# Windowed attention and feed-forward between two mixture-of-experts layers

A Trainium2 kernel in raw Bass, and a series of changes to it. Each change is traced through the code, then its result is given.

The kernel carries 2048 rows, in 16 tiles of 128, through a mixture-of-experts layer, windowed attention, a feed-forward layer and a second mixture-of-experts layer. Each layer gives each engine that it uses its own instruction stream, and semaphores alone order the streams. In the shared expert, step k multiplies into the PSUM banks `pG[k % 2]` and `pU[k % 2]`, the scalar engine takes the Silu into one half of `sg`, and the vector engine forms the product in `aT`; `up_done`, `silu_done` and `a_ready` count these three parts. Routing sorts the rows through DRAM by indirect DMA, and the results are gathered back the same way. Attention walks one sorted timeline of events on all engines, with scores, masked row maxima, transposed scores, exponentials and value products in turn.

## The inputs

The reference program's inputs, by name, type and shape:

~~~text
L0_attn_x: float32 [1, 2048, 128]
L0_attn_norm1_w: float32 [128]
L0_attn_norm1_b: float32 [128]
L0_attn_norm2_w: float32 [128]
L0_attn_norm2_b: float32 [128]
L0_attn_wq: float32 [128, 128]
L0_attn_wk: float32 [128, 128]
L0_attn_wv: float32 [128, 128]
L0_attn_wo: float32 [128, 128]
L0_attn_w1: float32 [512, 128]
L0_attn_b1: float32 [512]
L0_attn_w2: float32 [128, 512]
L0_attn_b2: float32 [128]
L0_attn_ls1: float32 [128]
L0_attn_ls2: float32 [128]
L0_ffn_Wr: float32 [128, 8]
L0_ffn_Wu: float32 [7, 128, 512]
L0_ffn_Wg: float32 [7, 128, 512]
L0_ffn_Wd: float32 [7, 512, 128]
L0_ffn_Wu_s: float32 [128, 512]
L0_ffn_Wg_s: float32 [128, 512]
L0_ffn_Wd_s: float32 [512, 128]
~~~

## The kernel

This version passes the check below. Parts that the changes do not touch are left out, as marked.

~~~python
import numpy as np
import concourse.bass as bass
from concourse import mybir
from contextlib import ExitStack
fp32 = mybir.dt.float32
bf16 = mybir.dt.bfloat16
u32 = mybir.dt.uint32
i32 = mybir.dt.int32
ALU = mybir.AluOpType
ACT = mybir.ActivationFunctionType
AX = mybir.AxisListType
P = 128
D = 128
SEQ = 2048
NT = SEQ // P
CH = 4
NCH = NT // CH
HID = 512
HC = HID // P
NE = 8
NX = NE - 1
NS = (SEQ + NX * (P - 1)) // P
PAST = NS * P
EPS = 1e-5
HEADS = 16
HD = D // HEADS
WINDOW = 125
NEG = -1e30
class Chain:
    def __init__(self, eng, sem):
        self.eng, self.sem, self.n = eng, sem, 0
    def mark(self, ins):
# ... lines 33 to 35 left out
    def link(self, ins):
        self.eng.wait_ge(self.sem, self.mark(ins))
class Consts:
    IDENT = 0
    BEFORE = IDENT + P
    IOTA8 = BEFORE + P
    KTILE = IOTA8 + NE
    ITILE = KTILE + NT
    HALF = ITILE + NS * (NX - 1)
    WIDTH = HALF + NT
def const_tables():
# ... lines 47 to 57 left out
    sign = np.where(np.arange(HD) < HD // 2, -1.0, 1.0)
    cos = np.repeat(np.cos(ang).T, HEADS, axis=0).astype(np.float32)
    sin = np.repeat((np.sin(ang) * sign).T, HEADS, axis=0).astype(np.float32)
    q, k = np.arange(P)[:, None], np.arange(2 * P)[None, :] - P
    ok = (q - k >= 0) & (q - k < WINDOW)
    mask = np.where(ok, 0.0, NEG).astype(np.float32)
    masks = np.concatenate([mask, mask[:, :P].T, mask[:, P:].T], axis=1)
    return c, cos, sin, masks
class SharedExpert:
    def __init__(self, nc, ctx, tag, W, hT, x_sb, lo, hi, pU, pG, pY, sg):
        def sem(name):
            return ctx.enter_context(nc.semaphore(f"{tag}_shared_{name}"))
        self.W, self.hT, self.x_sb, self.pU, self.pG, self.pY, self.sg = W, hT, x_sb, pU, pG, pY, sg
        self.lo, self.n, self.steps = lo, hi - lo, (hi - lo) * HC
        self.bufs = min(2, hi - lo)
        self.aT = ctx.enter_context(nc.sbuf_tensor(f"{tag}_shared_aT", [P, self.bufs * HC, 512], fp32))
        self.up_done = sem("up_done")
        self.silu_done = sem("silu_done")
        self.a_ready = sem("a_ready")
        self.down_done = sem("down_done")
        self.added = sem("added")
    def rows(self, c):
        return slice(512 * (self.lo + c), 512 * (self.lo + c) + 512)
    def pe_up(self, pe, k):
        c, j = divmod(k, HC)
        if k >= 2:
            pe.wait_ge(self.a_ready, k - 1)
        pe.matmul(self.pG[k % 2], self.W.Wgs[:, P * j:P * j + P], self.hT[:, self.rows(c)], start=True, stop=True)
        pe.matmul(self.pU[k % 2], self.W.Wus[:, P * j:P * j + P], self.hT[:, self.rows(c)], start=True,
                  stop=True).then_inc(self.up_done, 1)
    def pe_down(self, pe, c):
        pe.wait_ge(self.a_ready, HC * c + HC)
        if c >= 1:
            pe.wait_ge(self.added, c)
        b = HC * (c % self.bufs)
        for t in range(CH):
            for j in range(HC):
                last = pe.matmul(self.pY[:, P * t:P * t + P], self.aT[:, b + j, P * t:P * t + P], self.W.Wds[:, j, :],
                                 start=j == 0, stop=j == HC - 1)
        last.then_inc(self.down_done, 1)
    def act_silu(self, act, k):
        act.wait_ge(self.up_done, k + 1)
        if k >= 2:
            act.wait_ge(self.a_ready, k - 1)
        act.activation(self.sg[:, k % 2, :], self.pG[k % 2], ACT.Silu).then_inc(self.silu_done, 1)
    def dve_mult(self, dve, k):
        c, j = divmod(k, HC)
        dve.wait_ge(self.silu_done, k + 1)
        if c >= self.bufs:
            dve.wait_ge(self.down_done, c - self.bufs + 1)
        dve.tensor_tensor(self.aT[:, HC * (c % self.bufs) + j, :], self.pU[k % 2], self.sg[:, k % 2, :], ALU.mult
                          ).then_inc(self.a_ready, 1)
    def dve_add(self, dve, c):
        dve.wait_ge(self.down_done, c + 1)
        x = self.x_sb[:, CH * (self.lo + c):CH * (self.lo + c) + CH, :]
        dve.scalar_tensor_tensor(x, self.pY.rearrange("p (t d) -> p t d", d=D), 0.5, x, ALU.mult, ALU.add
                                 ).then_inc(self.added, 1)
FRONT = 2
FRONT_STEPS = HC * FRONT + 2
BACK = NCH - 1
GATHERED_AHEAD = 1
def gather_results(pool, C, z, gathered, g):
    for t in range(CH * g, CH * g + CH):
        pool.indirect_dma_start(z[:, t, :], None, C.ys_dram,
                                bass.IndirectOffsetOnAxis(C.get_at[:, t:t + 1], 0)).then_inc(gathered[g], 16)
def moe(nc, C, W, x_sb, z, tag, x_in, x_out):
    first = x_in is not None
    NORM_FROM = 0 if first else NCH - 1
    ctx = ExitStack()
    with ctx:
        def sb(name, shape, dt=fp32):
            return ctx.enter_context(nc.sbuf_tensor(f"{tag}_{name}", shape, dt))
        def sem(name):
            return ctx.enter_context(nc.semaphore(f"{tag}_{name}"))
        bank = [ctx.enter_context(nc.psum_tensor(f"{tag}_bank{k}", [P, 512], fp32)) for k in range(8)]
# ... lines 133 to 199 left out
        def _(sp):
            if first:
                for g in range(NCH):
                    sp.dma_start(x_sb[:, CH * g:CH * g + CH, :],
                                 x_in.rearrange("(t p) d -> p t d", p=P)[:, CH * g:CH * g + CH, :]
                                 ).then_inc(s_x[g], 16)
                C.load_moe_weights(sp)
                C.load_block_weights(sp)
            sp.wait_ge(s_scat, 16 * NT)
            for k, (lo, hi) in enumerate(load_parts):
                sp.dma_start(xs[:, lo:hi, :], hs_rows[:, lo:hi, :]).then_inc(s_xs[k], 16)
            for i in range(NS):
                sp.wait_ge(e_y, i + 1)
                sp.dma_start(ys_rows[:, i, :], ys[:, i % 4, :]).then_inc(s_ys[i % 4], 16)
            if not first:
                out_rows = x_out.rearrange("(t p) d -> p t d", p=P)
                for g in range(NCH):
                    sp.wait_ge(combined, CH * (g + 1))
                    sp.dma_start(out_rows[:, CH * g:CH * g + CH, :], x_sb[:, CH * g:CH * g + CH, :]
                                 ).then_inc(s_out, 16)
                sp.wait_ge(s_out, 16 * NCH)
        @block.gpsimd
        def _(pool):
            pool.wait_ge(C.s_const, 16)
            for g in range(NORM_FROM, NCH):
                pool.wait_ge(s_vareps, g - NORM_FROM + 1)
                pool.tensor_tensor(rstd[:, CH * g:CH * g + CH], mv[:, CH * g:CH * g + CH, 1],
                                   C.c[:, Consts.HALF:Consts.HALF + CH], ALU.pow).then_inc(s_rstd, 1)
            if first:
                pool.wait_ge(C.s_zeroed, 16 * 2)
            pool.wait_ge(s_put_at, 1)
            for t in range(NT):
                pool.indirect_dma_start(C.hs_dram, bass.IndirectOffsetOnAxis(put_at[:, t:t + 1], 0),
                                        h[:, t, :], None).then_inc(s_scat, 16)
            for k in range(4):
                pool.wait_ge(s_ys[k], 16 * len(range(k, NS, 4)))
            for g in range(GATHERED_AHEAD if first else NCH):
                gather_results(pool, C, z, gathered, g)
        @block.scalar
        def _(act):
            if first:
                C.load_consts(act)
            def evac_hT(n):
                g = NORM_FROM + n
                act.wait_ge(s_tr, n + 1)
                act.activation(hT[:, 512 * g:512 * g + 512], [pX, pAT][g % 2][:, :], ACT.Copy).then_inc(s_hT, 1)
            for n in range(NCH - NORM_FROM):
                evac_hT(n)
            act.wait_ge(s_ex_in, 1)
            act.activation(ex[:, :, :], lg[:, :, :], ACT.Exp).then_inc(s_ex, 1)
            for k in range(FRONT_STEPS):
                shared.act_silu(act, k)
            def evac_xsT(i):
                act.wait_ge(e_tr, i + 1)
                act.activation(xsT[:, i % 2, :], pX[:, 0:P], ACT.Copy).then_inc(e_xsT, 1)
            def store_y(i):
                act.wait_ge(e_dn, i + 1)
# ... lines 257 to 261 left out
            for i in range(NS):
# ... lines 263 to 265 left out
                else:
                    act.wait_ge(shared.a_ready, FRONT_STEPS)
                act.activation(sg[:, i % 2, :], pG[i % 2][:, :], ACT.Silu).then_inc(e_silu, 1)
                if i >= 2:
# ... lines 270 to 278 left out
        def _(dve):
# ... lines 280 to 284 left out
            def statistics(g):
# ... lines 286 to 293 left out
                dve.tensor_scalar(mv[:, CH * g:CH * g + CH, 1], mv[:, CH * g:CH * g + CH, 1], EPS, None,
                                  ALU.add).then_inc(s_vareps, 1)
            def normalize(g):
                dve.wait_ge(s_rstd, g - NORM_FROM + 1)
                for t in range(CH * g, CH * g + CH):
                    dve.tensor_scalar(h[:, t, :], x_sb[:, t, :], mv[:, t, 0:1], rstd[:, t:t + 1],
                                      ALU.subtract, ALU.mult).then_inc(s_h, 1)
            statistics(NORM_FROM)
            for g in range(NORM_FROM, NCH):
# ... lines 303 to 308 left out
            dve.tensor_tensor(lg[:, :, :], plog, top[:, :].unsqueeze(2).to_broadcast([P, NT, NE]),
                              ALU.subtract).then_inc(s_ex_in, 1)
            dve.wait_ge(s_ex_in, 1)
            ch.link(dve.tensor_scalar(cnt[:, :, :].rearrange("p e t -> p (e t)"),
# ... lines 313 to 319 left out
            dve.tensor_tensor(onehot[:, 0:NT, :], iota, top[:, :].unsqueeze(2).to_broadcast([P, NT, NE]),
                              ALU.is_equal).then_inc(s_oh, 1)
            dve.wait_ge(s_ex, 1)
            ch.link(dve.tensor_reduce(prob[:, :], ex[:, :, :], AX.X, ALU.add))
            ch.link(dve.reciprocal(prob[:, :], prob[:, :]))
            shared.dve_mult(dve, 0)
            ranks = pR[:, 256:256 + (NT + 1) * NE].rearrange("p (t e) -> p t e", e=NE)
            dve.wait_ge(s_rank, 1)
            ch.link(dve.tensor_copy(tiles[:, :], ranks[:, NT, :]))
            ch.link(dve.tensor_tensor(cnt[:, :, :], tiles[:, :].unsqueeze(2).to_broadcast([P, NE, NT]),
                                      C.c[:, Consts.KTILE:Consts.KTILE + NT].unsqueeze(1).to_broadcast([P, NE, NT]),
                                      ALU.is_gt))
            ch.link(dve.tensor_reduce(tiles[:, :], cnt[:, :, :], AX.X, ALU.add))
# ... lines 333 to 341 left out
            ch.link(dve.tensor_scalar(get_at[:, :], slot[:, :], float(PAST), None, ALU.min))
            ch.link(dve.tensor_tensor(past[:, :, :],
                                      C.c[0:1, Consts.ITILE:Consts.HALF].rearrange("p (i e) -> p i e", e=NX - 1),
                                      ends[0:1, 0:NX - 1].unsqueeze(1).to_broadcast([1, NS, NX - 1]), ALU.is_ge))
            ch.link(dve.tensor_reduce(eidf[:, :], past[:, :, :], AX.X, ALU.add))
            dve.tensor_copy(eid[:, :], eidf[:, :]).then_inc(s_eid, 1)
            for k in range(1, FRONT_STEPS):
                shared.dve_mult(dve, k)
                if k % HC == 2 and k > HC:
                    shared.dve_add(dve, k // HC - 1)
            shared.dve_add(dve, FRONT - 1)
            def evac_eT(i):
                dve.wait_ge(e_at, i + 1)
# ... lines 355 to 362 left out
            def combine(g):
                dve.wait_ge(gathered[g], 16 * CH)
                dve.wait_ge(shared.added, g + 1)
                for t in range(CH * g, CH * g + CH):
                    dve.scalar_tensor_tensor(x_sb[:, t, :], z[:, t, :], prob[:, t:t + 1], x_sb[:, t, :],
                                             ALU.mult, ALU.add).then_inc(combined, 1)
            for k in range(FRONT_STEPS, shared.steps):
                shared.dve_mult(dve, k)
# ... lines 371 to 381 left out
        def _(pe):
            ident = C.c[:, Consts.IDENT:Consts.IDENT + P]
            if first:
                pe.wait_ge(C.s_const, 16)
                pe.wait_ge(C.s_bits, 3)
            def turn(n):
                g = NORM_FROM + n
                pe.wait_ge(s_h, CH * n + CH)
                if n >= 2:
                    pe.wait_ge(s_hT, n - 1)
                for j in range(CH):
                    last = pe.transpose([pX, pAT][g % 2][:, P * j:P * j + P], h[:, CH * g + j, :], ident)
                last.then_inc(s_tr, 1)
            def logits(g):
                if g >= NORM_FROM:
                    pe.wait_ge(s_hT, g - NORM_FROM + 1)
                for t in range(CH * g, CH * g + CH):
                    last = pe.matmul(pR[:, NE * t:NE * t + NE], hT[:, P * t:P * t + P], W.Wr[:, :],
                                     start=True, stop=True)
                if g == NCH - 1:
                    last.then_inc(s_lg, 1)
            if first:
                turn(0)
                turn(1)
                pe.wait_ge(C.s_w[0], 16)
                logits(0)
                turn(2)
                logits(1)
                turn(3)
            else:
                logits(0)
                logits(1)
                turn(0)
            logits(2)
            logits(3)
            if first:
                pe.wait_ge(C.s_w[1], 16 * 3)
            shared.pe_up(pe, 0)
            def rank():
                pe.wait_ge(s_oh, 1)
                R = pR[:, 256:256 + (NT + 1) * NE]
                pe.matmul(R, C.before[:, :], onehot[:, :, :].rearrange("p t e -> p (t e)"), start=True, stop=False)
                for s in range(NT):
                    last = pe.matmul(R[:, NE * (s + 1):].rearrange("p (t e) -> p t e", e=NE), C.ones[:, :],
                                     onehot[:, s, :].unsqueeze(1).to_broadcast([P, NT - s, NE]),
                                     start=False, stop=s == NT - 1)
                last.then_inc(s_rank, 1)
            rank()
            for k in range(1, FRONT_STEPS):
                shared.pe_up(pe, k)
                if k % HC == 1 and k > HC:
                    shared.pe_down(pe, k // HC - 1)
            def expert_transpose(i):
                for k, (lo, hi) in enumerate(load_parts):
                    if i == lo:
                        pe.wait_ge(s_xs[k], 16)
                if i >= 1:
                    pe.wait_ge(e_xsT, i)
                pe.transpose(pX[:, 0:P], xs[:, i, :], ident).then_inc(e_tr, 1)
# ... lines 441 to 445 left out
            def expert_up(i):
# ... lines 447 to 450 left out
                else:
                    pe.wait_ge(shared.a_ready, FRONT_STEPS - 1 + i)
                pe.matmul(pG[i % 2][:, :], xsT[:, i % 2, :], W.Wg[:, bass.ds(e * HID, HID)], start=True, stop=True)
                pe.matmul(pU[i % 2][:, :], xsT[:, i % 2, :], W.Wu[:, bass.ds(e * HID, HID)], start=True,
                          stop=True).then_inc(e_up, 1)
            def expert_aT(i):
                pe.wait_ge(e_a, i + 1)
# ... lines 458 to 494 left out
            shared.pe_down(pe, shared.n - 1)
def layer_norm(dve, ch, src, stats, mv, dst, s_var, s_rstd, rstd, lo, hi, nth, s_done=None):
    for t in range(lo, hi):
        last = dve.bn_stats(stats[:, t, :], src[:, t, :])
# ... lines 499 to 501 left out
    ch.link(last)
    dve.tensor_scalar(mv[:, lo:hi, 1], mv[:, lo:hi, 1], EPS, None, ALU.add).then_inc(s_var, 1)
    dve.wait_ge(s_rstd, nth + 1)
    for t in range(lo, hi):
# ... lines 506 to 509 left out
    if s_done is None:
        ch.link(last)
SH = 2
SPT = HEADS // SH
NK = NT * SPT
LAG = 16
VALUES_AFTER = 2
MAX_AT, V_AT = 10.5, 16.0
OUT_AT = (-1, 2, 3)
NORM2_AT = (5.0, 7.0, 9.5)
NORM_AT = (-14, -10, -7)
TURN_AT = (0, 0.2, 2.5, 2.5)
PROJ_AT = ((6, 7, 14, 15), (1.5, 2.5, 7, 8), (6, 7, 14, 15), (6, 7, 14, 15))
SPLIT_AT = ((9.2, 17.2, 0), (4.7, 10.2, 0), (9.2, 17.2, 0), (9.2, 17.2, 0))
MROW = HD * 6
Q_PARTS = (0, 0, 1, 1, 0, 2)
K_PARTS = (0, 1, 0, 1, 2, 0)
def attention_timeline():
    ev = []
    for k in range(NK):
        ev.append((k, 0, ("scores", k)))
        ev.append((k + LAG, 1, ("turned", k)))
        ev.append((k + LAG + VALUES_AFTER, 2, ("values", k)))
    for t in range(NT):
        k = SPT * t
        ev.append((k + 9, 0, ("max_split", t)))
        ev.append((k + MAX_AT, 3, ("max_turn", t)))
        ev.append((k + MAX_AT + 0.2, 3, ("max_rows", t)))
        ev.append((k + V_AT, 3, ("v", t)))
        done = k + LAG + VALUES_AFTER + SPT
        for s in range(3):
            ev.append((done + OUT_AT[s], 3, ("out", t, s)))
        if t % CH == CH - 1 and t < NT - 1:
            c = t // CH
            for s in range(2):
                ev.append((done + NORM2_AT[s], 3, ("norm", c, 3 + s)))
            ev.append((done + NORM2_AT[2], 3, ("turn2", c)))
    for c in range(NCH):
        base = SPT * CH * (c - 1)
        for s in range(3):
            ev.append((base + (NORM_AT[s] if c else s - 3), 3, ("norm", c, s)))
        ev.append((base + TURN_AT[c], 3, ("turn", c)))
        for s, at in enumerate(PROJ_AT[c]):
            ev.append((base + at, 3, ("proj", c, s)))
        for which in range(2):
            at, pace = SPLIT_AT[c][which], SPLIT_AT[c][2]
            for i in range(5):
                ev.append((base + at + pace * i, 3, ("split", c, which, i)))
            ready = base + at + 5 * pace + 1
            free = base + LAG + 1 + SPT * which
            ev.append((max(ready, free) if c else base + 27 - 0.1 * which, 3, ("stack", c, which)))
    ev.sort(key=lambda e: e[:2])
    return [e[2] for e in ev]
def attention(nc, A, C, W, x_sb, z):
    ctx = ExitStack()
    with ctx:
        def sb(name, shape, dt=fp32):
            return ctx.enter_context(nc.sbuf_tensor(f"att_{name}", shape, dt))
        def sem(name):
            return ctx.enter_context(nc.semaphore(f"att_{name}"))
        pS = [ctx.enter_context(nc.psum_tensor(f"att_scores{k}", [P, SH, 2 * P], fp32)) for k in range(3)]
        pT = [ctx.enter_context(nc.psum_tensor(f"att_turned{k}", [P, SH, 2, P], fp32)) for k in range(3)]
        pO = ctx.enter_context(nc.psum_tensor("att_out", [P, 512], fp32))
        pM = ctx.enter_context(nc.psum_tensor("att_jobs", [P, 512], fp32))
# ... lines 574 to 615 left out
        s_S = sem("scores_done")
        s_max = sem("max_ready")
        s_ms = sem("max_parts_ready")
        s_mr = [sem(f"max_rows_ready{k}") for k in range(2)]
        s_T = sem("turned_done")
        s_exp = sem("exp_done")
        s_PV = sem("values_done")
        s_oe = sem("out_copied")
        timeline = attention_timeline()
        in_pM = ("max_turn", "v", "out", "turn", "proj", "turn2")
        job = {e: n for n, e in enumerate(e for e in timeline if e[0] in in_pM)}
        splits = {e: n for n, e in enumerate(e for e in timeline if e[0] == "split")}
        first = timeline.index(("scores", 0))
        early, main = timeline[:first], timeline[first:]
        STACKED = 16 * len(Q_PARTS)
        def split_part(eng, ch, c, which, i):
            a, b = part[:, which, 0, :], part[:, which, 1, :]
            p1, p2, p3 = (split[which][:, k, :] for k in range(3))
            if i == 0:
                eng.wait_ge(s_rope, 4 * c + 2 * which + 2)
                if c >= 1:
                    eng.wait_ge(s_stack[which], STACKED * c)
                eng.tensor_tensor(p1, a, b, ALU.add)
            if i == 1:
                ch.link(eng.tensor_tensor(a, a, b, ALU.add))
            if i == 2:
                eng.tensor_tensor(p2, a, p1, ALU.subtract)
            if i == 3:
                ch.link(eng.tensor_tensor(b, a, p1, ALU.subtract))
            if i == 4:
                eng.tensor_tensor(p3, b, p2, ALU.subtract).then_inc(s_split[which], 1)
        def walk(events, does):
            for e in events:
                if e[0] in does:
                    does[e[0]](*e[1:])
        block = ctx.enter_context(nc.Block())
        @block.sync
        def _(sp):
# ... lines 654 to 656 left out
            stack_fill = A["stack_fill"].bitcast(bf16)
            def fill(k):
                zero = stack_fill[0:1, :].rearrange("a (h n) -> a h n", n=512)
                ones = stack_fill[1:2, :].rearrange("a (h n) -> a h n", n=512)
                rest = P - MROW - 3
                sp.dma_start(qs[MROW:P, k, :, :], zero.to_broadcast([P - MROW, HEADS, 512])).then_inc(s_fill[k], 16)
                sp.dma_start(ks[MROW:MROW + 3, :, k, :], ones.to_broadcast([3, HEADS, 512])).then_inc(s_fill[k], 16)
                sp.dma_start(ks[MROW + 3:P, :, k, :], zero.to_broadcast([rest, HEADS, 512])).then_inc(s_fill[k], 16)
            def stack(c, which):
                sp.wait_ge(s_split[which], c + 1)
                if c >= 2 and which == 0:
                    sp.wait_ge(s_T, SPT * CH * (c - 1))
                    zero = stack_fill[0:1, :].rearrange("a (h n) -> a h n", n=512)
                    sp.dma_start(qs[MROW:MROW + 3, c % 2, :, :], zero.to_broadcast([3, HEADS, 512])
                                 ).then_inc(s_fill[c % 2], 16)
                if c >= 2 and which == 1:
                    sp.wait_ge(s_T, SPT * (CH * (c - 1) + 1))
                to = qs[:, c % 2, :, :] if which == 0 else ks[:, :, c % 2, :]
                for m, k in enumerate((Q_PARTS, K_PARTS)[which]):
                    sp.dma_start(to[HD * m:HD * m + HD, :, :], split[which][:, k, :]).then_inc(s_stack[which], 16)
                if which == (c > 0) and c + 2 < NCH:
                    load_rotary(c + 2)
# ... lines 679 to 690 left out
        def _(pool):
            ch = Chain(pool, s_p)
            norms = [0]
            def norm(c, s):
                if s in (2, 4):
                    return
                norms[0] += 1
                pool.wait_ge(s_var, norms[0])
                pool.tensor_tensor(rstd[:, CH * c:CH * c + CH], mv[:, CH * c:CH * c + CH, 1],
                                   C.c[:, Consts.HALF:Consts.HALF + CH], ALU.pow).then_inc(s_rstd, 1)
            def do_split(c, which, i):
                if (c, which) != (0, 1):
                    split_part(pool, ch, c, which, i)
            def max_split(t):
                pool.wait_ge(s_max, HEADS * (t + 1))
                m, (p1, p2, p3) = mx[:, t % 4, :], (mparts[:, t % 2, HEADS * k:HEADS * k + HEADS] for k in range(3))
                ch.link(pool.tensor_copy(p1, m))
                ch.link(pool.tensor_tensor(mrest[:, :], m, p1, ALU.subtract))
                ch.link(pool.tensor_copy(p2, mrest[:, :]))
                pool.tensor_tensor(p3, mrest[:, :], p2, ALU.subtract).then_inc(s_ms, 1)
            gather_results(pool, C, z, C.gathered["m1"], 1)
            norm(0, 0)
            norm(0, 1)
            gather_results(pool, C, z, C.gathered["m1"], 2)
            gather_results(pool, C, z, C.gathered["m1"], 3)
            walk(early[early.index(("norm", 0, 1)) + 1:], {"norm": norm, "split": do_split})
            walk(main, {"norm": norm, "split": do_split, "max_split": max_split})
        @block.scalar
        def _(act):
            def turn(c):
                act.wait_ge(s_full, job[("turn", c)] + 1)
                act.activation(hT[:, 512 * c:512 * c + 512], pM[:, :], ACT.Identity,
                               scale=W.n1w[:, 0:1], bias=W.n1b[:, 0:1]).then_inc(s_free, 1)
            def v(t):
                act.wait_ge(s_full, job[("v", t)] + 1)
                if t >= 3:
                    act.wait_ge(s_PV, SPT * (t - 1))
                act.activation(va[:, t % 3, :, 0:HD], pM[:, 0:P].rearrange("p (h d) -> p h d", d=HD),
                               ACT.Copy).then_inc(s_free, 1)
# ... lines 730 to 735 left out
            def out(t, s):
                if s == 0:
                    act.wait_ge(s_PV, SPT * (t + 1))
                    if t >= 1:
                        act.wait_ge(s_full, job[("out", t - 1, 0)] + 1)
# ... lines 741 to 745 left out
            def turned(k):
# ... lines 747 to 751 left out
                else:
                    src, dst = pT[k % 3][:, :, :, :], pt[:, k % 4, :, :, :]
                act.activation(dst, src, ACT.Exp).then_inc(s_exp, 1)
            def turn2(c):
                act.wait_ge(s_full, job[("turn2", c)] + 1)
# ... lines 757 to 765 left out
        def _(dve):
            ch = Chain(dve, s_v)
            norms = [0]
            def norm(c, s):
                lo, hi = CH * c, CH * c + CH
                if s == 0:
                    dve.wait_ge(C.gathered["m1"][c], 16 * CH)
                    if c >= BACK:
                        dve.wait_ge(shared.added, c - BACK + 1)
                    for t in range(lo, hi):
                        dve.scalar_tensor_tensor(x_sb[:, t, :], z[:, t, :], C.prob[:, t:t + 1], x_sb[:, t, :],
                                                 ALU.mult, ALU.add).then_inc(s_comb, 1)
                    dve.wait_ge(s_comb, hi)
                if s in (1, 2, 4):
                    dve.wait_ge(s_rstd, norms[0])
                    for t in range(lo, hi):
                        src, dst = (x_sb[:, t, :], z[:, t, :]) if s == 1 else (z[:, t, :], h[:, t, :])
                        last = dve.tensor_scalar(dst, src, mv[:, t, 0:1], rstd[:, t:t + 1],
                                                 ALU.subtract, ALU.mult)
                    if s != 1:
                        last.then_inc(s_h, 1)
                        return
                    ch.link(last)
                if s == 3:
                    dve.wait_ge(s_free, job[("out", c * CH + CH - 1, 2)] + 1)
                src = x_sb if s == 0 else z
                for t in range(lo, hi):
                    last = dve.bn_stats(stats[:, t, :], src[:, t, :])
                ch.link(last)
                for t in range(lo, hi):
                    last = dve.bn_aggr(mv[:, t, :], stats[:, t, :])
                ch.link(last)
                dve.tensor_scalar(mv[:, lo:hi, 1], mv[:, lo:hi, 1], EPS, None, ALU.add).then_inc(s_var, 1)
                norms[0] += 1
            def proj(c, s):
                dve.wait_ge(s_full, job[("proj", c, s)] + 1)
                dve.wait_ge(s_rot[c % 2], 32 * (c // 2 + 1))
                if c >= 1:
                    dve.wait_ge(s_split[s // 2], c)
                src = proj_bank.get(("proj", c, s), pM[:, :])
                dve.scalar_tensor_tensor(part[:, s // 2, s % 2, :], src, HD ** -0.5 if s < 2 else 1.0,
                                         rot[:, c % 2, s % 2, :], ALU.mult, ALU.mult).then_inc(s_rope, 1)
                dve.wait_ge(s_rope, 4 * c + s + 1)
                dve.sem_inc(s_free, 1)
            def out(t, s):
# ... lines 811 to 819 left out
                if s == 2:
                    dve.wait_ge(s_full, job[("out", t, 2)] + 1)
                    dve.tensor_tensor(z[:, t, :], pM[:, 0:P], z[:, t, :], ALU.add).then_inc(s_free, 1)
            def scores(k):
                t = k // SPT
                dve.wait_ge(s_S, k + 1)
                for i in range(SH):
# ... lines 827 to 830 left out
                    if t >= 4 and head == 0:
                        dve.wait_ge(s_ms, t - 3)
                    keys = slice(0, 2 * P) if t else slice(P, 2 * P)
                    dve.tensor_tensor_reduce(junk[:, n % 4, keys], pS[k % 3][:, i, keys],
                                             C.masks32[:, keys], 1.0, -3e38, ALU.add, ALU.max,
                                             mx[:, t % 4, head:head + 1]).then_inc(s_max, 1)
            def do_split(c, which, i):
                if (c, which) == (0, 1):
                    split_part(dve, ch, c, which, i)
            does = {"norm": norm, "proj": proj, "out": out, "scores": scores, "split": do_split}
            ch.link(dve.memset(va[:, :, :, :], 1.0))
            dve.wait_ge(C.s_w2, 16 * C.N_W2)
            ch.link(dve.tensor_tensor(W.woT[:, :], W.woT[:, :], W.ls1[:, :], ALU.mult))
            shared.dve_mult(dve, 0)
            shared.dve_mult(dve, 1)
            norm(0, 0)
            shared.dve_mult(dve, 2)
            norm(0, 1)
            shared.dve_mult(dve, 3)
            norm(0, 2)
            rest = early[early.index(("norm", 0, 2)) + 1:]
            added = rest.index(("split", 0, 1, 4)) + 1
            walk(rest[:added], does)
            shared.dve_add(dve, 0)
            walk(rest[added:], does)
            dve.memset(pO[:, :], 0.0).then_inc(s_va, 1)
            walk(main, does)
        @block.tensor
        def _(pe):
# ... lines 860 to 871 left out
            def turn(c):
                start(("turn", c))
                pe.wait_ge(s_h, nth_norm[c, 2])
                for j in range(CH):
                    last = pe.transpose(pM[:, P * j:P * j + P], h[:, CH * c + j, :], ident)
                last.then_inc(s_full, 1)
# ... lines 878 to 883 left out
            def proj(c, s):
                start(("proj", c, s))
                pe.matmul(proj_bank.get(("proj", c, s), pM[:, :]), (W.wqT, W.wqrT, W.wkT, W.wkrT)[s][:, :], hT[:, 512 * c:512 * c + 512],
                          start=True, stop=True).then_inc(s_full, 1)
            def v(t):
                start(("v", t))
# ... lines 890 to 896 left out
            def out(t, s):
# ... lines 898 to 905 left out
                if s == 2:
                    pe.matmul(pM[:, 0:P], oo[:, :], W.woT[:, :], start=True, stop=True).then_inc(s_full, 1)
            def key_tile(t):
                return slice(P * (t % (2 * CH)), P * (t % (2 * CH)) + P)
            def scores(k):
                t = k // SPT
                c, j = divmod(t, CH)
                if k % (SPT * CH) == 0:
                    for which in range(2):
                        pe.wait_ge(s_stack[which], STACKED * (c + 1))
                    pe.wait_ge(s_fill[c % 2], 16 * (3 + (c >= 2)))
                if k >= 3:
                    pe.wait_ge(s_max, SH * (k - 2))
                for i in range(SH):
                    head = (SH * k + i) % HEADS
# ... lines 921 to 930 left out
            def turned(k):
                t = k // SPT
                c, j = divmod(t, CH)
                if k % SPT == 0:
                    pe.wait_ge(s_mr[t % 2], 48 * (t // 2 + 1))
                if k >= 3:
                    pe.wait_ge(s_exp, k - 2)
                sides = (0, 1) if t else (1,)
                dst = pT[k % 3]
                mask = C.masksT[:, :].rearrange("p (s q) -> p s q", q=P)[:, sides[0]:, :]
                pe.matmul(dst[:, :, sides[0]:, :], C.identb[:, :],
                          mask.unsqueeze(1).to_broadcast([P, SH, len(sides), P]), start=True, stop=False)
                for i in range(SH):
                    head = (SH * k + i) % HEADS
                    keys = ks[:, head, :, :].rearrange("p c n -> p (c n)")
                    for s in sides:
                        last = pe.matmul(dst[:, i, s, :], keys[:, key_tile(t - 1 + s)],
                                         qs[:, c % 2, head, P * j:P * j + P], start=False,
                                         stop=i == SH - 1 and s == 1)
                last.then_inc(s_T, 1)
            def values(k):
                t = k // SPT
                if k == 0:
                    pe.wait_ge(s_free, job[("v", 0)] + 1)
                if k % SPT == 0 and t >= 1:
                    pe.wait_ge(s_free, job[("v", t)] + 1)
                    pe.wait_ge(s_oe, t)
                pe.wait_ge(s_exp, k + 1)
                for i in range(SH):
                    head = (SH * k + i) % HEADS
                    s, g = divmod(head, 4)
                    dst = pO[32 * g:32 * g + 2 * HD, P * s:P * s + P]
                    if t:
                        pe.matmul(dst, va[:, (t - 1) % 3, head, :], pt[:, k % 4, i, 0, :], start=True, stop=False)
                    last = pe.matmul(dst, va[:, t % 3, head, :], pt[:, k % 4, i, 1, :], start=t == 0, stop=True)
                last.then_inc(s_PV, 1)
# ... lines 967 to 974 left out
            walk(early[projected:], does)
            pe.wait_ge(shared.added, 1)
            walk(main, does)
def ffn(nc, C, W, x_sb, z):
    ctx = ExitStack()
    with ctx:
        def sb(name, shape, dt=fp32):
            return ctx.enter_context(nc.sbuf_tensor(f"ffn_{name}", shape, dt))
        def sem(name):
            return ctx.enter_context(nc.semaphore(f"ffn_{name}"))
        bank = [ctx.enter_context(nc.psum_tensor(f"ffn_bank{k}", [P, 512], fp32)) for k in range(8)]
# ... lines 986 to 1004 left out
        NK = NCH * HC
# ... lines 1006 to 1008 left out
        def _(pool):
            ch = Chain(pool, s_p)
            def pow(n):
                lo = CH * norms[n]
                pool.wait_ge(s_var, n + 1)
                pool.tensor_tensor(rstd[:, lo:lo + CH], mv[:, lo:lo + CH, 1],
                                   C.c[:, Consts.HALF:Consts.HALF + CH], ALU.pow).then_inc(s_rstd, 1)
            def residual(g):
                xg = x_sb[:, CH * g:CH * g + CH, :]
                ch.link(pool.tensor_tensor(xg, xg, z[:, CH * g:CH * g + CH, :], ALU.add))
                pool.tensor_tensor(xg, xg, W.b2[:, :].unsqueeze(1).to_broadcast([P, CH, D]), ALU.add).then_inc(s_xz, 1)
            pow(0)
            ch.link(pool.tensor_tensor(W.b2[:, :], W.b2[:, :], W.ls2[:, :], ALU.mult))
            residual(0)
            residual(1)
            pow(1)
            residual(2)
            pow(2)
            residual(3)
            pow(3)
        @block.vector
        def _(dve):
            ch = Chain(dve, s_v)
            def norm(n, src):
                layer_norm(dve, ch, src, stats, mv, h, s_var, s_rstd, rstd, CH * norms[n], CH * norms[n] + CH, n, s_h)
            norm(0, z)
            dve.tensor_tensor(W.w2T[:, :, :], W.w2T[:, :, :], W.ls2[:, :].unsqueeze(1).to_broadcast([P, HC, D]),
                              ALU.mult).then_inc(s_w, 1)
            for g in range(NCH):
                dve.wait_ge(s_dn, g + 1)
                dve.wait_ge(s_xz, g + 1)
                xg = x_sb[:, CH * g:CH * g + CH, :]
                dve.tensor_tensor(xg, pY[g % 2][:, :].rearrange("p (t d) -> p t d", d=D), xg, ALU.add).then_inc(s_add, 1)
                if g < NCH - 1:
                    dve.wait_ge(s_add, g + 1)
                    norm(g + 1, x_sb)
        @block.scalar
        def _(act):
            def turned(n):
                g = norms[n]
                act.wait_ge(s_tr, n + 1)
                if n == 0:
                    act.activation(hT[:, 512 * g:512 * g + 512], pT[n % 2][:, :], ACT.Identity,
                                   scale=W.n2w[:, 0:1], bias=W.n2b[:, 0:1]).then_inc(s_hT, 1)
                else:
                    act.activation(hT[:, 512 * g:512 * g + 512], pT[n % 2][:, :], ACT.Copy).then_inc(s_hT, 1)
            for k in range(NK):
                g, c = divmod(k, HC)
                act.wait_ge(s_up, k + 1)
                if g >= 2:
                    act.wait_ge(s_dn, g - 1)
                act.activation(fT[:, g % 2, c, :], pF[c][:, :], ACT.Gelu, bias=W.b1[:, c:c + 1]).then_inc(s_g, 1)
                if k == HC + 1:
                    turned(0)
                if g >= 2 and c == HC - 1:
                    turned(g - 1)
            turned(NCH - 1)
# ... lines 1066 to 1068 left out
            def turn(n):
                pe.wait_ge(s_h, CH * n + CH)
                if n >= 2:
                    pe.wait_ge(s_hT, n - 1)
                for j in range(CH):
                    last = pe.transpose(pT[n % 2][:, P * j:P * j + P], h[:, CH * norms[n] + j, :], ident)
                last.then_inc(s_tr, 1)
# ... lines 1076 to 1102 left out
def store(nc, x_sb, x_out):
    with nc.semaphore("stored") as s_out, nc.Block() as block:
        @block.sync
        def _(sp):
            sp.dma_start(x_out.rearrange("(t p) d -> p t d", p=P), x_sb[:, :, :]).then_inc(s_out, 16)
            sp.wait_ge(s_out, 16)
class Shared:
    pass
def program(nc, A, out, upto="x3"):
    ctx = ExitStack()
    with ctx:
        def sb(name, shape, dt=fp32):
            return ctx.enter_context(nc.sbuf_tensor(name, shape, dt))
        def sem(name):
            return ctx.enter_context(nc.semaphore(name))
        C, W = Shared(), Shared()
        C.hs_dram = nc.dram_tensor("sorted_rows", [PAST + SEQ, D], fp32).ap()
        C.ys_dram = nc.dram_tensor("sorted_results", [PAST + P, D], fp32).ap()
# ... lines 1121 to 1144 left out
        def load_moe_weights(eng):
# ... lines 1146 to 1154 left out
            ):
                eng.dma_start(dst, src).then_inc(C.s_w[kind], 16)
            eng.wait_ge(C.s_zero, 1)
            for dst, n in ((C.hs_dram[0:PAST, :], NS), (C.ys_dram[PAST:PAST + P, :], 1)):
                eng.dma_start(dst.rearrange("(t p) d -> p t d", p=P),
                              C.zeros[:, 0:1, :].to_broadcast([P, n, D])).then_inc(C.s_zeroed, 16)
        def load_block_weights(eng):
            def row(name):
                return A[name].rearrange("(a n) -> a n", a=1).to_broadcast([P, D])
            def column(name):
                return A[name].rearrange("(p a) -> p a", a=1)
# ... lines 1166 to 1173 left out
            ):
                eng.dma_start(dst, src).then_inc(C.s_w2, 16)
        def make_consts(nc, dve):
            dve.memset(C.zeros[:, :, :], 0.0).then_inc(C.s_zero, 1)
            dve.wait_ge(C.s_const, 16)
            dve.tensor_copy(C.before[:, :], C.c[:, Consts.BEFORE:Consts.BEFORE + P]).then_inc(C.s_bits, 1)
            dve.memset(C.ones[:, :], 1.0).then_inc(C.s_bits, 1)
            dve.tensor_copy(C.identb[:, :], C.c[:, Consts.IDENT:Consts.IDENT + P])
            dve.wait_ge(C.s_mask, 16)
            dve.tensor_copy(C.masksT[:, :], C.masks32[:, 2 * P:4 * P]).then_inc(C.s_bits, 1)
        C.zeros = sb("zeros", [P, 1, D])
        C.s_mask = sem("masks_loaded")
        C.s_w2 = sem("block_weights_loaded")
        C.masks32 = sb("masks32", [P, 4 * P])
        C.masksT = sb("masksT", [P, 2 * P], bf16)
        C.identb = sb("identb", [P, P], bf16)
        W.wqT, W.wqrT, W.wkT, W.wkrT, W.wvT, W.woT = (
            sb(n + "_sb", [D, D]) for n in ("wqT", "wqrT", "wkT", "wkrT", "wvT", "woT"))
        W.w1T = sb("w1T_sb", [D, HID])
        W.w2T = sb("w2T_sb", [P, HC, D])
        W.b1 = sb("b1_sb", [P, HC])
# ... lines 1195 to 1209 left out
_INS = ["L0_attn_x", "L0_attn_norm1_w", "L0_attn_norm1_b", "L0_attn_norm2_w", "L0_attn_norm2_b",
# ... lines 1211 to 1226 left out
def kernel(**inputs):
# ... lines 1228 to 1231 left out
    args = {n: nc.dram_tensor(n, a.shape, mybir.dt.from_np(a.dtype), kind="ExternalInput").ap()
            for n, a in arrays.items()}
    out = nc.dram_tensor("out", (1, SEQ, D), fp32, kind="ExternalOutput").ap()
# ... lines 1235 to 1238 left out
~~~

## The check

Each version is built for the chip and then run in the instruction-level simulator with its race detector on. The run must end, and the outputs must be finite and agree with the reference within bounds. A version can fail by a data race (a PSUM bank conflict among them), a semaphore race, a deadlock, NaN or inf, wrong values, a read of memory that it has not written, or a refusal by the build. The simulator fills memory that was never written with NaN and refuses most reads of bytes that still belong to an earlier tile.

## Change 1, to the kernel above

~~~diff
--- before.py
+++ after.py
@@ -405,18 +405,20 @@
                 turn(1)
                 pe.wait_ge(C.s_w[0], 16)
                 logits(0)
+                pe.wait_ge(C.s_w[1], 16 * 3)
+                shared.pe_up(pe, 0)
                 turn(2)
                 logits(1)
+                shared.pe_up(pe, 1)
                 turn(3)
+                logits(2)
             else:
-                logits(0)
-                logits(1)
+                shared.pe_up(pe, 0)
+                for g in range(NCH - 1):
+                    logits(g)
                 turn(0)
-            logits(2)
-            logits(3)
-            if first:
-                pe.wait_ge(C.s_w[1], 16 * 3)
-            shared.pe_up(pe, 0)
+                shared.pe_up(pe, 1)
+            logits(NCH - 1)
             def rank():
                 pe.wait_ge(s_oh, 1)
                 R = pR[:, 256:256 + (NT + 1) * NE]
~~~

The tensor engine calls `pe_up(0)` and `pe_up(1)` earlier, among the turns and logits of `moe`, and the loops after `rank()` stay as they are. Two things are to be checked: whether `up_done` at `k + 1` means that step k's matmuls into `pG` and `pU` are complete and final, and whether the `hT` rows and weights are ready at the earlier place.

The tensor engine issues `pe_up(0)` and `pe_up(1)` among the turns, and after `rank()` the loop `for k in range(1, FRONT_STEPS)` issues `pe_up(1)` again. Its wait on `a_ready` is under `if k >= 2`, so neither call of step 1 waits. The early calls take `up_done` to 2, and that count lets `act_silu(1)` read `pG[1]`.

The repeated step opens with a matmul into `pG[1]`. It stands behind the wait for `s_oh` in `rank()`, which the vector engine raises before `dve.wait_ge(s_ex, 1)`, while `act_silu(1)` comes after the Exp that raises `s_ex`. So the write and the Silu's read of one bank are unordered: a data race. The repeat also takes `up_done` to 3, letting `act_silu(2)` run ahead of step 2's matmuls; that comes later, since `pe_up(2)` follows the repeat.

With `first`, `logits(0)` has waited for `s_hT` at 1 and `C.s_w[1]` is waited for at 48 before `pe_up(0)`. The inputs of step 0 are ready.

Verdict: it fails with a data race.

Result: the version failed with a data race.

~~~text
PsumBankConflict: PSUM bank conflict (core 0): PE WRITE(m1_bank5) and the earlier Activation READ(m1_bank5) both use PSUM bank 5, partitions 0-31, and nothing orders them: the earlier instruction is Activation instruction #9 and engine PE is only synchronized with Activation instructions through #6. Two engines may not access one 2048-byte PSUM bank within the same 32-partition quadrant at the same time, reads included and whether or not their bytes overlap (here partitions 0-127 on Activation and 0-127 on PE): the bank is one single-ported RAM per partition and the hardware does not arbitrate. On trn2 the NEFF runs to completion and NRT reports TRAINIUM_NC_ERROR_TYPE_PSUM_COLLISION (NRT_EXEC_COMPLETED_WITH_ERR, code 1004), a colliding read can return corrupted data and a colliding Activation or DVE write is mostly dropped; measured for every pairing of a PE write, an Activation read or write and a DVE read or write in one block, clean across quadrants and across banks. Order the two with a semaphore wait, or put them on different banks. (neuron-cc's scheduler fences such pairs, in a pass concourse does not run; Tile serializes the accesses to each PSUM bank.)
[cut]
~~~

## Change 2, to the kernel above

~~~diff
--- before.py
+++ after.py
@@ -243,11 +243,20 @@
                 g = NORM_FROM + n
                 act.wait_ge(s_tr, n + 1)
                 act.activation(hT[:, 512 * g:512 * g + 512], [pX, pAT][g % 2][:, :], ACT.Copy).then_inc(s_hT, 1)
-            for n in range(NCH - NORM_FROM):
-                evac_hT(n)
+            if first:
+                evac_hT(0)
+                evac_hT(1)
+                shared.act_silu(act, 0)
+                evac_hT(2)
+                shared.act_silu(act, 1)
+                evac_hT(3)
+            else:
+                shared.act_silu(act, 0)
+                evac_hT(0)
+                shared.act_silu(act, 1)
             act.wait_ge(s_ex_in, 1)
             act.activation(ex[:, :, :], lg[:, :, :], ACT.Exp).then_inc(s_ex, 1)
-            for k in range(FRONT_STEPS):
+            for k in range(2, FRONT_STEPS):
                 shared.act_silu(act, k)
             def evac_xsT(i):
                 act.wait_ge(e_tr, i + 1)
@@ -345,7 +354,7 @@
                                       ends[0:1, 0:NX - 1].unsqueeze(1).to_broadcast([1, NS, NX - 1]), ALU.is_ge))
             ch.link(dve.tensor_reduce(eidf[:, :], past[:, :, :], AX.X, ALU.add))
             dve.tensor_copy(eid[:, :], eidf[:, :]).then_inc(s_eid, 1)
-            for k in range(1, FRONT_STEPS):
+            for k in range(2, FRONT_STEPS):
                 shared.dve_mult(dve, k)
                 if k % HC == 2 and k > HC:
                     shared.dve_add(dve, k // HC - 1)
@@ -405,18 +414,20 @@
                 turn(1)
                 pe.wait_ge(C.s_w[0], 16)
                 logits(0)
+                pe.wait_ge(C.s_w[1], 16 * 3)
+                shared.pe_up(pe, 0)
                 turn(2)
                 logits(1)
+                shared.pe_up(pe, 1)
                 turn(3)
+                logits(2)
             else:
-                logits(0)
-                logits(1)
+                shared.pe_up(pe, 0)
+                for g in range(NCH - 1):
+                    logits(g)
                 turn(0)
-            logits(2)
-            logits(3)
-            if first:
-                pe.wait_ge(C.s_w[1], 16 * 3)
-            shared.pe_up(pe, 0)
+                shared.pe_up(pe, 1)
+            logits(NCH - 1)
             def rank():
                 pe.wait_ge(s_oh, 1)
                 R = pR[:, 256:256 + (NT + 1) * NE]
~~~

The scalar and tensor engines take shared steps 0 and 1 earlier, among the `hT` copies, turns and logits, and the later scalar and vector loops begin at step 2. Two things are to be checked: whether the tensor engine issues `pe_up` once for each step that `up_done` counts, and whether the vector engine's `dve_mult` calls cover every step that waits on `a_ready` rely on.

The tensor engine issues `pe_up(1)` early and again from `for k in range(1, FRONT_STEPS)`, so `up_done` stands at 3 before step 2 begins. With `first`, the repeat itself meets no reader of `pG[1]`: `logits(NCH - 1)` waited for `s_hT` at 4, which `evac_hT(3)` raises after `act_silu(1)` on an in-order queue.

Then `act_silu(2)` waits for `up_done` at 3, already there, and `a_ready` at 1. `pe_up(2)` waits for `a_ready` at 1 too. `dve_mult(0)` raises it and frees both: the tensor engine writes `pG[0]` while the scalar engine reads it. Step 2's own count is the fourth, which `act_silu(2)` does not wait for. Two engines in one bank and quadrant with no order are a data race.

The vector engine calls `dve_mult(0)` and then steps 2 to 9, so `aT[:, 1, :]` gets no product for chunk 0. `pe_down(0)` waits for `a_ready` at 4, which steps 0, 2, 3 and 4 supply, and reads the unwritten `j = 1`. That second fault comes later, because `pe_down(0)` follows `pe_up(5)`.

Verdict: it fails with a data race.

Result: the version failed with a data race.

~~~text
PsumBankConflict: PSUM bank conflict (core 0): Activation READ(m1_bank4) and the earlier PE WRITE(m1_bank4) both use PSUM bank 4, partitions 0-31, and nothing orders them: the earlier instruction is PE instruction #56 and engine Activation is only synchronized with PE instructions through #55. Two engines may not access one 2048-byte PSUM bank within the same 32-partition quadrant at the same time, reads included and whether or not their bytes overlap (here partitions 0-127 on PE and 0-127 on Activation): the bank is one single-ported RAM per partition and the hardware does not arbitrate. On trn2 the NEFF runs to completion and NRT reports TRAINIUM_NC_ERROR_TYPE_PSUM_COLLISION (NRT_EXEC_COMPLETED_WITH_ERR, code 1004), a colliding read can return corrupted data and a colliding Activation or DVE write is mostly dropped; measured for every pairing of a PE write, an Activation read or write and a DVE read or write in one block, clean across quadrants and across banks. Order the two with a semaphore wait, or put them on different banks. (neuron-cc's scheduler fences such pairs, in a pass concourse does not run; Tile serializes the accesses to each PSUM bank.)
[cut]
~~~

## Change 3, to the kernel above

~~~diff
--- before.py
+++ after.py
@@ -243,11 +243,20 @@
                 g = NORM_FROM + n
                 act.wait_ge(s_tr, n + 1)
                 act.activation(hT[:, 512 * g:512 * g + 512], [pX, pAT][g % 2][:, :], ACT.Copy).then_inc(s_hT, 1)
-            for n in range(NCH - NORM_FROM):
-                evac_hT(n)
+            if first:
+                evac_hT(0)
+                evac_hT(1)
+                shared.act_silu(act, 0)
+                evac_hT(2)
+                shared.act_silu(act, 1)
+                evac_hT(3)
+            else:
+                shared.act_silu(act, 0)
+                evac_hT(0)
+                shared.act_silu(act, 1)
             act.wait_ge(s_ex_in, 1)
             act.activation(ex[:, :, :], lg[:, :, :], ACT.Exp).then_inc(s_ex, 1)
-            for k in range(FRONT_STEPS):
+            for k in range(2, FRONT_STEPS):
                 shared.act_silu(act, k)
             def evac_xsT(i):
                 act.wait_ge(e_tr, i + 1)
@@ -323,6 +332,7 @@
             ch.link(dve.tensor_reduce(prob[:, :], ex[:, :, :], AX.X, ALU.add))
             ch.link(dve.reciprocal(prob[:, :], prob[:, :]))
             shared.dve_mult(dve, 0)
+            shared.dve_mult(dve, 1)
             ranks = pR[:, 256:256 + (NT + 1) * NE].rearrange("p (t e) -> p t e", e=NE)
             dve.wait_ge(s_rank, 1)
             ch.link(dve.tensor_copy(tiles[:, :], ranks[:, NT, :]))
@@ -345,7 +355,7 @@
                                       ends[0:1, 0:NX - 1].unsqueeze(1).to_broadcast([1, NS, NX - 1]), ALU.is_ge))
             ch.link(dve.tensor_reduce(eidf[:, :], past[:, :, :], AX.X, ALU.add))
             dve.tensor_copy(eid[:, :], eidf[:, :]).then_inc(s_eid, 1)
-            for k in range(1, FRONT_STEPS):
+            for k in range(2, FRONT_STEPS):
                 shared.dve_mult(dve, k)
                 if k % HC == 2 and k > HC:
                     shared.dve_add(dve, k // HC - 1)
@@ -405,18 +415,20 @@
                 turn(1)
                 pe.wait_ge(C.s_w[0], 16)
                 logits(0)
+                pe.wait_ge(C.s_w[1], 16 * 3)
+                shared.pe_up(pe, 0)
                 turn(2)
                 logits(1)
+                shared.pe_up(pe, 1)
                 turn(3)
+                logits(2)
             else:
-                logits(0)
-                logits(1)
+                shared.pe_up(pe, 0)
+                for g in range(NCH - 1):
+                    logits(g)
                 turn(0)
-            logits(2)
-            logits(3)
-            if first:
-                pe.wait_ge(C.s_w[1], 16 * 3)
-            shared.pe_up(pe, 0)
+                shared.pe_up(pe, 1)
+            logits(NCH - 1)
             def rank():
                 pe.wait_ge(s_oh, 1)
                 R = pR[:, 256:256 + (NT + 1) * NE]
@@ -427,9 +439,9 @@
                                      start=False, stop=s == NT - 1)
                 last.then_inc(s_rank, 1)
             rank()
-            for k in range(1, FRONT_STEPS):
+            for k in range(2, FRONT_STEPS):
                 shared.pe_up(pe, k)
-                if k % HC == 1 and k > HC:
+                if k % HC == 1:
                     shared.pe_down(pe, k // HC - 1)
             def expert_transpose(i):
                 for k, (lo, hi) in enumerate(load_parts):
~~~

Shared steps 0 and 1 move earlier on the scalar and tensor engines and step 1 on the vector engine, and the later loops of all three begin at step 2. Two things are to be checked: whether the interleaved waits on `s_tr`, `s_hT`, `up_done` and `silu_done` can all be met in the new orders, and whether `pe_up`, `act_silu` and `dve_mult` each run once per step.

With `first`, the tensor engine runs `turn(0)`, `turn(1)`, `logits(0)`, `pe_up(0)`, `turn(2)`, `logits(1)`, `pe_up(1)`, `turn(3)`, `logits(2)`, `logits(3)`. The scalar engine waits for `s_tr` 1 and 2, `up_done` 1, `s_tr` 3, `up_done` 2, `s_tr` 4, the order in which these rise. From `logits(0)` on, the tensor engine needs `s_hT` at 1, 1, 2, 2, 3, 4, each from a copy whose inputs it issued earlier. In the other layer `up_done` 1, `s_tr` 1, `up_done` 2 match `pe_up(0)`, `turn(0)`, `pe_up(1)`. `act_silu(1)` precedes the Exp, so `silu_done` is 2 once the vector engine passes `s_ex`. Every wait can be met. Steps 0 and 1 read the `hT` columns of `logits(0)`: with `first` they follow its wait for them and the wait on `C.s_w[1]`, and in the other layer the kernel before the change already opened with `logits(0)` reading them with no wait.

Each engine takes steps 0 and 1 early and then `range(2, FRONT_STEPS)`, 2 to 9: one call per step. With `k` starting at 2, `k % HC == 1` picks 5 and 9, giving `pe_down` 0 and 1. `pe_up(k)` and `act_silu(k)` wait for `a_ready` at `k - 1`, so `dve_mult(k - 2)`, itself behind that step's Silu, has finished with the same banks and `sg` half.

Verdict: it passes the check.

Result: the version passed the check.
